# A change to a kernel

A Trainium2 kernel in raw Bass. Each change is traced through the code before it is run; then its result is given, and at the end why.

## The inputs

From the reference program:

~~~python
kernel_name = 'mk_gnn_preln_d1_gnn_r32_d9c630'
~~~

The reference program's inputs, by name, type and shape:

~~~text
x: float32 [500, 256]
src: int32 [16500]
dst: int32 [16500]
edge_attr_128: float32 [16500, 128]
edge_weight: float32 [16500]
L0_gnn_w1: float32 [256, 64]
L0_gnn_b1: float32 [64]
L0_gnn_kw1: float32 [128, 32]
L0_gnn_kb1: float32 [32]
L0_gnn_kw2: float32 [32, 4160]
L0_gnn_kb2: float32 [4160]
L0_gnn_w2: float32 [64, 256]
L0_gnn_b2: float32 [256]
L0_gnn_g_in: float32 [256]
L0_gnn_be_in: float32 [256]
L0_gnn_m_in: float32 [256]
L0_gnn_v_in: float32 [256]
L0_gnn_g_msg: float32 [64]
L0_gnn_be_msg: float32 [64]
L0_gnn_m_msg: float32 [64]
L0_gnn_v_msg: float32 [64]
L0_gnn_g_upd: float32 [64]
L0_gnn_be_upd: float32 [64]
L0_gnn_m_upd: float32 [64]
L0_gnn_v_upd: float32 [64]
L0_gnn_g_out: float32 [256]
L0_gnn_be_out: float32 [256]
L0_gnn_m_out: float32 [256]
L0_gnn_v_out: float32 [256]
~~~

## The kernel

This version passes the check below. Parts that the changes do not touch are left out, as marked.

~~~python
import concourse.bass as bass
from concourse import mybir
from contextlib import ExitStack
N, D, E, H, KH, DE = 500, 256, 16500, 64, 32, 128
P = 128
TILES = -(-E // P)
QT = 4
HT = QT // 2
GQ = 4
GT = QT * GQ
GROUPS = TILES // GT
assert TILES == GROUPS * GT + 1
FQUADS = GROUPS * GQ
QUADS = FQUADS + 1
PAIRS = 2 * FQUADS + 1
HALVES = 4
WIN = 2 * HALVES
C1 = KH + 1
RW = HALVES * C1
# ... lines 20 to 22 left out
AW = N // 2 + HALVES - 1
NC, NP = 4, N // 4
SETTLED = 5
# ... lines 26 to 46 stand in the diff
SETS = 6
# ... lines 48 to 54 stand in the diff
    ACT = mybir.ActivationFunctionType
    AX = mybir.AxisListType
    ds = bass.ds
    table = nc.dram_tensor("m_table", (2 * N, P), fp32).ap()
    with ExitStack() as ctx:
        def sb(name, shape, dt=fp32):
            return ctx.enter_context(nc.sbuf_tensor(name, shape, dt))
        def pb(name, shape, dt=fp32):
            return ctx.enter_context(nc.psum_tensor(name, shape, dt))
# ... lines 64 to 69 stand in the diff
        tile_i = sb("tile_i", [P, TILES], i32)
        ea = sb("ea", [P, LEAD + 1, GT * P])
        ea_last = sb("ea_last", [P, P])
        prm = sb("prm", [P, PARAMS])
        last = PARAMS - H
        w1s, kw1s, colp, we, ident, pcol, pair_sum = (prm[:, a:b] for a, b in (
# ... lines 76 to 84 left out
        w2t_s = sb("w2t_s", [P, 2, P])
        var = sb("var", [P, SETS])
        sd = sb("sd", [P, SETS])
        rs = sb("rs", [P, SETS])
        nt = sb("nt", [P, SETS])
# ... lines 90 to 97 stand in the diff
        mv = sb("mv", [NP, NC, 2])
        lv = sb("lv", [NP, NC])
        lsd = sb("lsd", [NP, NC])
        lrs = sb("lrs", [NP, NC])
        lnt = sb("lnt", [NP, NC])
# ... lines 103 to 109 stand in the diff
        mtab = sb("mtab", [NP, NC, 2, P])
        nid = sb("nid", [P, NC, HT * P], fp16)
        par_i = sb("par_i", [P, TILES], i32)
        tpar_i = sb("tpar_i", [P, TILES], i32)
        par = sb("par", [P, TILES, 2])
        gidx = sb("gidx", [P, TILES], i32)
        base = sb("base", [P, TILES])
        half_f = sb("half_f", [1, TILES - 1 + GT])
        half_i = sb("half_i", [1, TILES - 1 + GT], i32)
        rel = sb("rel", [P, TILES])
        off = rel
        worst = sb("worst", [P, 1])
        bad = sb("bad", [P, 1])
        back_in = sb("back_in", [P, TILES - SETTLED * GT])
        late = sb("late", [P, 1])
        ones = sb("ones", [P, 1])
        root_of_one = sb("root_of_one", [P, 1])
        flag = sb("flag", [1, 1], i32)
        wsel = sb("wsel", [P, TILES, 2, HALVES])
# ... lines 129 to 134 stand in the diff
        rhs = sb("rhs", [P, 2, QT, C1, HALVES])
        am = sb("am", [P, CA, AW])
        idle = sb("idle", [P, 512], bf16)
        updt = lit[:, 0, 0:N // 2]
        usum = lit[:, 1, :].rearrange("p (c b n) -> p c b n", c=2, b=2)
        outs = h[:].rearrange("p (c b) d -> p c b d", b=2)
# ... lines 141 to 147 stand in the diff
        gathered = [sem(f"gathered{i}") for i in range(GQ)]
        dv = sem("dv")
        win_step = sem("win_step")
        cleared = sem("cleared")
        ones_ready = sem("ones_ready")
        idle_ready = sem("idle_ready")
        stats_ready = sem("stats_ready")
# ... lines 155 to 173 stand in the diff
        y_turned = sem("y_turned")
# ... lines 175 to 180 stand in the diff
        back_done = sem("back_done")
        added = sem("added")
        sweep_done = sem("sweep_done")
        first_half_made = sem("first_half_made")
        u_done = sem("u_done")
        halves_copied = sem("halves_copied")
# ... lines 187 to 193 stand in the diff
        out_ready = sem("out_ready")
# ... lines 195 to 201 stand in the diff
        def finish(eng, missed, sweep, ending=None, redo=None):
            with eng.If(missed < 1):
# ... lines 204 to 221 left out
        def _(sp):
# ... lines 223 to 231 left out
            sp.dma_start(ea[:, LEAD, :], ea_t[:, LEAD * GT * P:(LEAD + 1) * GT * P]).then_inc(ea_in[0], 16)
            for g in range(LEAD + 1, GROUPS):
                sp.wait_ge(y_made, YQ_BEFORE + (g - LEAD) * GQ)
                sp.dma_start(ea[:, g % SLOTS, :], ea_t[:, g * GT * P:(g + 1) * GT * P]).then_inc(ea_in[g - LEAD], 16)
                blocks = slice(K_PARTS[g - SLOTS], K_PARTS[g - SLOTS + 1])
                sp.dma_start(kbd[:, blocks, :], kmat[:, blocks, :]).then_inc(ld["k"], 16)
# ... lines 238 to 242 left out
        def _(pool):
            def load_src(part):
                cols = slice(sum(SRC_PARTS[:part]) * HT * P, sum(SRC_PARTS[:part + 1]) * HT * P)
# ... lines 246 to 259 stand in the diff
                    elif not first_sweep:
                        pool.wait_ge(back_done, p0)
                    if not first_sweep:
                        pool.sem_inc(gather_may_start, 1)
                    for t in range(HT if qi < FQUADS else 1):
                        pool.indirect_dma_start(
                            out=sg[:, slot, t, :], out_offset=None, in_=table,
                            in_offset=bass.IndirectOffsetOnAxis(ap=gidx[:, t0 + t:t0 + t + 1].bitcast(u32), axis=0)
                        ).then_inc(gathered[slot], 16)
# ... lines 269 to 274 stand in the diff
        def _(act):
            act.wait_ge(ones_ready, 1)
            nc.scalar.activation(root_of_one[:], ones[:], ACT.Sqrt)
            act.dma_start(xs[rest], x_rows[rest]).then_inc(ld["x"], 16)
            act.dma_start(ends[:], src_dst).then_inc(ld["ends"], 16)
            act.dma_start(tile_i[:], tile_dst.to_broadcast([P, TILES])).then_inc(ld["tile"], 16)
            nc.scalar.copy(am[:, AM_SPLIT:, :], zero[:].unsqueeze(2).to_broadcast([P, CA - AM_SPLIT, AW])
                           ).then_inc(cleared, 1)
            def rectify(number, quads, buf, bank, parts=P, width=QT * P):
                act.wait_ge(y_made, quads)
                nc.scalar.activation(buf[0:parts, 0:width], bank[0:parts, 0:width], ACT.Relu,
                                     bias=kb1c[0:parts]).then_inc(y_rectified, 1)
            def store_r(t0, number, tiles=GT):
                act.wait_ge(y_turned, number + 1)
                if tiles == GT:
                    nc.scalar.copy(rsb[:, ds(t0, GT), :].rearrange("p (j i) c -> p i j c", i=QT),
                                   pr[:, 1, :].rearrange("p (i j c) -> p i j c", i=QT, j=GQ)).then_inc(edge_taken, 1)
# ... lines 292 to 301 stand in the diff
            act.wait_ge(hT_ready, 1)
            for a in range(2):
# ... lines 304 to 312 stand in the diff
            rectify(1, 2 * GQ, yr[:, 1], y_bank(1))
            store_r(0, 0)
            def sweep(s):
                f0, p0, t0 = s * FQUADS, s * PAIRS, s * TILES
                first_sweep = isinstance(s, int)
                def take_r(tile, qi, slot, tiles=QT, first=False):
                    if not first:
                        act.wait_ge(back_done, p0 + 2 * (qi - 3))
                    nc.scalar.copy(rq[:, slot, 0:tiles, 0:KH], rsb[:, ds(tile, tiles), :]).then_inc(r_ready, 1)
                def place_messages(qi, tile, pq, first=False):
# ... lines 323 to 335 stand in the diff
                            place_messages(qi + 1, tile + QT + HT, (q + 1) % 2, first and q == 0)
# ... lines 337 to 342 stand in the diff
                        if edge and q == GQ - 1:
                            store_r(g * GT + LEAD * GT, g + BEFORE)
# ... lines 345 to 362 stand in the diff
                    with act.Fori(GROUPS - LEAD, GROUPS - 1) as g:
                        group(g)
                else:
# ... lines 366 to 376 stand in the diff
                for c in range(2):
                    act.wait_ge(u_done, c + 1)
                    nc.scalar.copy(usum[:, c], pr[:, :, c * P:c * P + NP]).then_inc(halves_copied, 1)
                    act.wait_ge(halves_summed, c + 1)
                    nc.scalar.activation(updt[:, c * NP:(c + 1) * NP], pf[:, c, 0:NP], ACT.Relu,
                                         scale=scl[:, UPD:UPD + 1], bias=bia[:, UPD:UPD + 1]).then_inc(updt_ready, 1)
# ... lines 383 to 387 left out
        def _(dve):
            done = [0]
            def step(ins):
                done[0] += 1
                ins.then_inc(dv, 1)
# ... lines 393 to 402 stand in the diff
            nc.vector.memset(ones_wide[:], 1.0)
            nc.vector.memset(mtab[:], 0.0)
# ... lines 405 to 407 left out
            dve.wait_ge(ld["x"], 32)
            for c in range(NC):
                ins = nc.vector.bn_stats(st[:, c, :], xs[:, c // 2, c % 2, :])
            step(ins)
# ... lines 412 to 425 stand in the diff
            step(nc.vector.tensor_tensor(nt[:], nt[:], scl[:], ALU.mult))
            nc.vector.tensor_tensor(bia[:], colp[:, SETS:2 * SETS], nt[:], ALU.subtract).then_inc(scales_ready, 1)
# ... lines 428 to 430 left out
            for k in ("ends", "tile"):
                dve.wait_ge(ld[k], 16)
# ... lines 433 to 437 left out
            dve.sem_inc(ids_ready, 1)
            step(nc.vector.tensor_single_scalar(tpar_i[:], tile_i[:], 1, op=ALU.bitwise_and))
            step(nc.vector.tensor_tensor(base[:], tile_i[:], tpar_i[:], ALU.subtract))
            nc.vector.tensor_scalar_mul(half_f[:, 0:SETTLED * GT], base[0:1, 0:SETTLED * GT], 0.5)
            step(nc.vector.tensor_scalar(half_f[:, SETTLED * GT:TILES], base[0:1, SETTLED * GT:], 0.5, float(NP),
# ... lines 443 to 448 stand in the diff
                        ins = nc.vector.scalar_tensor_tensor(out=wsel[:, :, b, a], in0=rel[:],
                                                             scalar=float(2 * a + b), in1=we[:],
                                                             op0=ALU.is_equal, op1=ALU.mult)
# ... lines 452 to 477 stand in the diff
                def one_hot(qi, slot, chunks=range(NC), first=False):
                    if chunks[0] == 0 and not first:
                        dve.wait_ge(front_done, f0 + (qi - 3))
                    n, at = len(chunks), slice(chunks[0], chunks[-1] + 1)
                    ins = nc.vector.tensor_tensor(
                        oh[:, slot, at, :],
                        srcb[0:NP, ds(qi * (HT * P), HT * P)].unsqueeze(1).to_broadcast([NP, n, HT * P]),
                        nid[0:NP, at, :], ALU.is_equal)
                    if chunks[-1] == NC - 1:
                        ins.then_inc(onehot_ready, 1)
                def outer(t0, qi, q, h, tiles=HT, first=False):
                    if h == 0:
                        dve.wait_ge(r_ready, q0 + (qi + 1))
                    if not first:
                        dve.wait_ge(back_done, p0 + 2 * (qi - 2) + (h + 1))
# ... lines 493 to 497 left out
                def load_places(t0):
                    dve.reg_load(regs[:], half_i[0:1, ds(t0, GT + 1)])
                def places(first, tiles=QT):
                    return [dve.snap(r, min_val=0, max_val=AW - HALVES) for r in regs[first:first + tiles]]
                def add(place, qi, q, t, first=False):
# ... lines 503 to 509 left out
                    nc.vector.tensor_tensor(win, win, got.rearrange("p (c a) -> p c a", a=HALVES),
                                            ALU.add).then_inc(added, 1)
                def group(g, first=False, last=False):
                    for q in range(GQ):
                        qi, t0 = g * GQ + q, g * GT + q * QT
                        outers = 2 if not last or q < GQ - 2 else 1 if q == GQ - 2 else 0
                        at = places(q * QT)
                        if q == GQ - 1 and not last:
                            load_places(g * GT + GT)
                        for t in range(QT):
                            add(at[t], qi, q, t, first and q == 0)
                            if t % HT == 0 and t // HT < outers:
# ... lines 522 to 546 stand in the diff
                        dve.wait_ge(ld[f"src{part}"], 16)
                    with dve.Fori(2 * part - 1, 2 * part + 1) as g:
# ... lines 549 to 551 left out
                dve.wait_ge(added, a0 + TILES)
            sweep(0)
            dve.sem_inc(sweep_done, 1)
            missed = load_flag(dve)
            def ending():
                dve.wait_ge(xb_ready, 1)
# ... lines 558 to 586 left out
        def _(pe):
            def edge_quad(j, ea_quad, bank, width=QT * P):
                nc.tensor.matmul(bank[j * KH:(j + 1) * KH, 0:width], kw1s, ea_quad, start=True, stop=True,
                                 tile_position=(0, j * KH)).then_inc(y_made, 1)
            def turn(number, buf, parts=P, tiles=QT):
                pe.wait_ge(y_rectified, number + 1)
                if not isinstance(number, int) or number > 0:
                    pe.wait_ge(edge_taken, number)
                for i in range(tiles):
                    ins = nc.tensor.transpose(pr[:, 1, i * P:i * P + parts], buf[0:parts, i * P:(i + 1) * P],
                                              ident[0:parts, 0:parts])
                ins.then_inc(y_turned, 1)
            def early_quads(g, quads):
                for j in quads:
                    if j % 2 == 0:
                        pe.wait_ge(ea_pre[2 * g + j // 2], 16)
                    edge_quad(j, ea[:, g, j * QT * P:(j + 1) * QT * P], y_bank(g))
            def keep_busy(times, bank):
                for i in range(times):
                    nc.tensor.matmul(bank, idle[:, 0:P], idle[:], start=True, stop=True)
# ... lines 607 to 659 stand in the diff
                for i in steps:
                    if i == 0:
                        for b in range(2):
                            for j, (k0, at) in enumerate(((K_EVEN, EVEN_B), (K_ODD, ODD_B))):
                                ins = nc.tensor.matmul(pr[j * H:(j + 1) * H, b, into], kbd[:, k0, :], am[:, at + b, nodes],
# ... lines 665 to 675 left out
            def sweep(s):
                f0, q0, p0 = s * FQUADS, s * QUADS, s * PAIRS
                first_sweep = isinstance(s, int)
                def front(qi, slot, first=False):
                    pe.wait_ge(onehot_ready, f0 + (qi + 1))
# ... lines 681 to 691 stand in the diff
                    pq, slot = q % 2, q % GQ
                    for h in range(-(-tiles // HT)):
# ... lines 694 to 700 stand in the diff
                        pe.wait_ge(rhs_ready, p0 + 2 * qi + (h + 1))
                        if not first:
                            pe.wait_ge(added, s * TILES + QT * (qi - 2) + (h + 1) * HT)
                        bank = pa[:, 2 * pq + h, :]
# ... lines 705 to 710 left out
                        nc.tensor.matmul(bank[:, RW:RW + n * WIN],
                                         rq[:, slot, h * HT:(h + 1) * HT, :].rearrange("p t c -> p (t c)"),
# ... lines 713 to 734 stand in the diff
                        if part == 0:
                            pe.wait_ge(added, SETTLED * GT)
                            pe.wait_ge(edge_taken, EDGE_STEPS)
                            pe.wait_ge(ld["k"], K_LOADS)
                        if part >= 0:
                            ins = update(0, range(part * UPD_PART, (part + 1) * UPD_PART))
                            if part == UPDATES - 1:
# ... lines 742 to 751 stand in the diff
                    for g in range(SETTLED, GROUPS):
                        group(g, last=g == GROUPS - 1, updates=True)
# ... lines 754 to 785 left out
def kernel(x, src, dst, edge_attr_128, edge_weight, **params):
# ... lines 787 to 791 left out
    src, dst, w = np.asarray(src), np.asarray(dst), np.asarray(edge_weight)
    pad = TILES * P - E
    src = np.concatenate([src, np.zeros(pad, src.dtype)])
# ... lines 795 to 807 stand in the diff
    kmat[0:C1, K_EVEN] = kern[:, 0, :]
    kmat[H:H + C1, K_ODD] = kern[:, 0, :]
    w2t = p["w2"].T.reshape(2, P, H).transpose(1, 0, 2)
# ... lines 811 to 816 stand in the diff
                                  np.stack(cols, axis=1), w.reshape(TILES, P).T, np.eye(P, dtype=np.float32),
                                  np.arange(P, dtype=np.float32)[:, None],
                                  np.tile(np.eye(H, dtype=np.float32), (2, 1))], axis=1),
# ... lines 820 to 829 left out
~~~

## The check

Each version is built for the chip and then run in the instruction-level simulator with its race detector on. The run must end, and the outputs must be finite and agree with the reference within bounds. A version can fail by a data race, a semaphore race, a deadlock, NaN or inf, wrong values, a read of memory that it has not written, or a refusal by the build. The simulator fills memory that was never written with NaN and refuses most reads of bytes that still belong to an earlier tile. The race detector takes semaphore waits and drains, with what follows from them, as order. Queue order serves between TensorE's matmuls and transposes, except in the row-tile case below; on another engine it does not order a compute instruction's write after an earlier compute instruction's read, whatever the distance. It also counts as data races, when nothing orders them, two engines on one PSUM bank and 32-partition quadrant, reads included; two matmuls from different row tiles of one tiling mode into one bank and quadrant; and two Pool instructions in which different Q7 cores both read or both write the same 16 partitions, the cores being counted from each operand's start partition. A wait on an engine's compute instruction covers its earlier compute instructions. Most reads of SBUF or PSUM bytes last written under another tensor's name are refused, padding included.

## Change 1, to the kernel above

~~~diff
--- before.py
+++ after.py
@@ -26,21 +26,22 @@
 UPD_PART = 2
 UPDATES = 9
 SWEEPS = -(-N // WIN)
-LEAD = 4
+LEAD = 3
+SPEC = 2
 BEFORE = LEAD + 1
 EDGE_STEPS = BEFORE + GROUPS - LEAD
 SLOTS = LEAD + 1
 FULL_NP = 112
 AM_SPLIT = CA // 2
 K_EVEN, K_ODD, K_BLOCKS = C1, C1 + 1, C1 + 2
-K_PARTS = (0, 12, 24, K_BLOCKS)
+K_PARTS = (0, 9, 18, 27, K_BLOCKS)
 UPD_STEPS = 1 + (C1 + 1) // 2
-WARM_FRONT = 20
+WARM_FRONT = 26
 K_LOADS = 16 * (len(K_PARTS) - 1)
 OUT_AFTER = 6
 YQ_BEFORE = LEAD * GQ + 1
 SRC_PARTS = (2 * GQ,) * 4
-SRC_AFTER = (1, 9, 17)
+SRC_AFTER = (3, 9, 17)
 assert sum(SRC_PARTS) == FQUADS
 BN_EPS = LN_EPS = 1e-5
 MID = (WIN - 1) / 2
@@ -48,7 +49,7 @@
 IN, MSG, UPD, OUT = slice(0, 2), 2, 3, slice(4, 6)
 COLS = 5 * SETS + 1
 PARAMS = 2 * H + KH + COLS + TILES + P + 1 + H
-def gnn_kernel(nc, x, src_row, src_dst, tile_dst, params, ea_t, kmat, w2t, out):
+def gnn_kernel(nc, x, src_row, src_first, src_dst, tile_dst, params, ea_t, kmat, w2t, out):
     fp32, bf16, fp16, i32, u32 = (mybir.dt.float32, mybir.dt.bfloat16, mybir.dt.float16, mybir.dt.int32,
                                   mybir.dt.uint32)
     ALU = mybir.AluOpType
@@ -64,6 +65,7 @@
         def sem(name):
             return ctx.enter_context(nc.semaphore(name))
         xs = sb("xs", [NP, 2, 2, D])
+        srcx = sb("srcx", [P, SPEC * HT * P], fp16)
         srcb = sb("srcb", [P, FQUADS * HT * P], fp16)
         ends = sb("ends", [P, 2, TILES], i32)
         srce, dste = ends[:, 0, :], ends[:, 1, :]
@@ -90,8 +92,9 @@
         scl = sb("scl", [P, SETS])
         bia = sb("bia", [P, SETS])
         w2e = sb("w2e", [P, D])
+        shift = sb("shift", [P, D])
         diag = sb("diag", [P, 2, 2, P])
-        ones_wide = sb("ones_wide", [P, NP])
+        ones_wide = sb("ones_wide", [P, P])
         yr = sb("yr", [P, 2, QT * P])
         zero = sb("zero", [P, 1])
         st = sb("st", [NP, NC, 6])
@@ -103,7 +106,7 @@
         lnb = sb("lnb", [NP, NC])
         h = sb("h", [NP, NC, D])
         lit = sb("lit", [P, 2, N])
-        mt = sb("mt", [H, N])
+        mt = sb("mt", [P, N // 2])
         m3 = sb("m3", [NP, NC, 3, H], bf16)
         mrem = sb("mrem", [NP, NC, H])
         mrem2 = sb("mrem2", [NP, NC, H])
@@ -129,6 +132,7 @@
         wa = sb("wa", [P, TILES, HALVES])
         rsb = sb("rsb", [P, TILES, KH])
         rq = sb("rq", [P, GQ, QT, H])
+        ohx = sb("ohx", [NP, SPEC, NC, HT * P], bf16)
         oh = sb("oh", [NP, GQ, NC, HT * P], bf16)
         sg = sb("sg", [P, GQ, HT, P])
         sm = sb("sm", [P, 2, HT, 2, H])
@@ -141,7 +145,7 @@
         pf = pb("pf", [P, 2, 512])
         pr = pb("pr", [P, 2, 512])
         pa = pb("pa", [P, 4, 512])
-        ld = {k: sem("ld_" + k) for k in ("x", "src0", "src1", "src2", "src3", "ends", "tile", "k", "w2", "prm",
+        ld = {k: sem("ld_" + k) for k in ("x", "first", "src0", "src1", "src2", "src3", "ends", "tile", "k", "w2", "prm",
                                           "ea_last")}
         ea_pre = [sem(f"ea_pre{i}") for i in range(2 * LEAD)]
         ea_in = [sem(f"ea_in{i}") for i in range(GROUPS - LEAD)]
@@ -155,19 +159,22 @@
         roots_ready = sem("roots_ready")
         scales_ready = sem("scales_ready")
         h_ready = sem("h_ready")
+        h_last_ready = sem("h_last_ready")
         hT_ready = sem("hT_ready")
         li_ready = sem("li_ready")
         z_ready = sem("z_ready")
         mt_ready = sem("mt_ready")
         mT_ready = sem("mT_ready")
         m3_ready = sem("m3_ready")
+        mT_again = sem("mT_again")
         mtab_ready = sem("mtab_ready")
         table_sent = sem("table_sent")
         ids_ready = sem("ids_ready")
         bad_ready = sem("bad_ready")
         badsum_ready = sem("badsum_ready")
         flag_ready = sem("flag_ready")
-        index_ready = sem("index_ready")
+        places_ready = sem("places_ready")
+        weights_ready = sem("weights_ready")
         gather_may_start = sem("gather_may_start")
         y_made = sem("y_made")
         y_rectified = sem("y_rectified")
@@ -175,6 +182,7 @@
         edge_taken = sem("edge_taken")
         r_ready = sem("r_ready")
         onehot_ready = sem("onehot_ready")
+        extra_ready = sem("extra_ready")
         front_done = sem("front_done")
         sm_ready = sem("sm_ready")
         rhs_ready = sem("rhs_ready")
@@ -187,7 +195,7 @@
         halves_summed = sem("halves_summed")
         updt_ready = sem("updt_ready")
         diag_ready = sem("diag_ready")
-        out_terms = sem("out_terms")
+        shift_ready = sem("shift_ready")
         xb_ready = sem("xb_ready")
         w2e_ready = sem("w2e_ready")
         out_mm = sem("out_mm")
@@ -195,7 +203,7 @@
         out_sent = sem("out_sent")
         block = ctx.enter_context(nc.Block())
         def y_bank(number):
-            return pa[:, number + 1, :] if number in (1, 2) else pr[:, 0, :]
+            return pa[:, 2, :] if number == 1 else pr[:, 0, :]
         def load_flag(eng):
             eng.wait_ge(flag_ready, 1)
             return eng.value_load(flag[0:1, 0:1], min_val=0, max_val=P)
@@ -246,14 +254,37 @@
                 pool.dma_start(srcb[:, cols], src_row[:, cols].to_broadcast([P, SRC_PARTS[part] * HT * P])
                                ).then_inc(ld[f"src{part}"], 16)
             nc.gpsimd.memset(am[:, 0:AM_SPLIT, :], 0.0).then_inc(cleared, 1)
+            pool.dma_start(srcx[:], src_first.to_broadcast([P, SPEC * HT * P])).then_inc(ld["first"], 16)
             load_src(0)
+            pool.wait_ge(scales_ready, 1)
+            last = NC - 1
+            nc.gpsimd.tensor_scalar(h[:, last, :], xs[:, last // 2, last % 2, :], lrs[:, last:NC], lnb[:, last:NC],
+                                    ALU.mult, ALU.add).then_inc(h_last_ready, 1)
+            pool.wait_ge(h_last_ready, 1)
+            nc.gpsimd.tensor_scalar_max(h[:, last, :], h[:, last, :], 0.0).then_inc(h_last_ready, 1)
+            pool.wait_ge(places_ready, 1)
+            pool.wait_ge(ld["prm"], 16)
+            for a in range(HALVES):
+                for b in range(2):
+                    ins = nc.gpsimd.tensor_scalar(wsel[:, :, b, a], rel[:], float(2 * a + b), None, ALU.is_equal)
+            ins.then_inc(weights_ready, 1)
+            pool.wait_ge(weights_ready, 1)
+            nc.gpsimd.tensor_tensor(wsel[:].rearrange("p t b a -> p t (b a)"), wsel[:].rearrange("p t b a -> p t (b a)"),
+                                    we[:].unsqueeze(2).to_broadcast([P, TILES, WIN]), ALU.mult).then_inc(weights_ready, 1)
+            pool.wait_ge(weights_ready, 2)
+            nc.gpsimd.tensor_tensor(wa[:], wsel[:, :, 0, :], wsel[:, :, 1, :], ALU.add).then_inc(weights_ready, 1)
+            pool.wait_ge(scales_ready, 2)
+            for a in range(2):
+                for j, v in enumerate((scl, bia)):
+                    ins = nc.gpsimd.tensor_scalar_mul(diag[:, j, a, :], ident, v[:, 4 + a:5 + a])
+            ins.then_inc(diag_ready, 1)
             pool.wait_ge(ids_ready, 1)
             def sweep(s):
                 p0 = s * PAIRS
                 first_sweep = isinstance(s, int)
                 if first_sweep:
                     pool.wait_ge(table_sent, 32)
-                for qi in range(QUADS):
+                for qi in range(SPEC if first_sweep else 0, QUADS):
                     slot, t0 = qi % GQ, qi * QT
                     if qi >= GQ:
                         pool.wait_ge(back_done, p0 + (2 * (qi - GQ) + 1))
@@ -269,6 +300,11 @@
                     if first_sweep and qi in SRC_AFTER:
                         load_src(1 + SRC_AFTER.index(qi))
             sweep(0)
+            pool.wait_ge(shift_ready, 1)
+            for c in range(2):
+                ins = nc.gpsimd.tensor_tensor(xs[:, c], xs[:, c], shift[0:NP].unsqueeze(1).to_broadcast([NP, 2, D]),
+                                              ALU.add)
+            ins.then_inc(xb_ready, 1)
             missed = load_flag(pool)
             finish(pool, missed, sweep)
         @block.scalar
@@ -292,10 +328,11 @@
                 else:
                     nc.scalar.copy(rsb[:, t0, :], pr[:, 1, 0:KH]).then_inc(edge_taken, 1)
             act.wait_ge(stats_ready, 1)
-            nc.scalar.activation(lsd[:], lv[:], ACT.Sqrt)
+            nc.scalar.activation(lsd[:], lv[:], ACT.Sqrt).then_inc(roots_ready, 1)
+            act.wait_ge(stats_ready, 2)
             nc.scalar.activation(sd[:], var[:], ACT.Sqrt).then_inc(roots_ready, 1)
             act.wait_ge(scales_ready, 1)
-            for c in range(NC):
+            for c in range(NC - 1):
                 nc.scalar.activation(h[:, c, :], xs[:, c // 2, c % 2, :], ACT.Relu, scale=lrs[:, c:c + 1],
                                      bias=lnb[:, c:c + 1]).then_inc(h_ready, 1)
             act.wait_ge(scales_ready, 2)
@@ -304,9 +341,14 @@
                 nc.scalar.activation(lit[:, a, :], pf[:, a, 0:N], ACT.Relu, scale=scl[:, a:a + 1],
                                      bias=bia[:, a:a + 1]).then_inc(li_ready, 1)
             act.wait_ge(z_ready, 1)
-            nc.scalar.activation(mt[:], pa[0:H, 0, 0:N], ACT.Relu, scale=scl[0:H, MSG:MSG + 1],
-                                 bias=bia[0:H, MSG:MSG + 1]).then_inc(mt_ready, 1)
+            nc.scalar.activation(mt[:], pa[:, 0, 0:N // 2], ACT.Relu, scale=scl[:, MSG:MSG + 1],
+                                 bias=bia[:, MSG:MSG + 1]).then_inc(mt_ready, 1)
             rectify(0, GQ, yr[:, 0], y_bank(0))
+            act.wait_ge(mT_again, 1)
+            mp = pa[0:NP, 3, 0:NC * H].rearrange("p (c k) -> p c k", k=H)
+            for b in range(2):
+                ins = nc.scalar.copy(mtab[:, :, b, b * H:(b + 1) * H], mp)
+            ins.then_inc(mtab_ready, 1)
             act.wait_ge(mtab_ready, 1)
             for part in (full, rest):
                 act.dma_start(table_rows[part], mtab_rows[part]).then_inc(table_sent, 16)
@@ -323,13 +365,23 @@
                     act.wait_ge(front_done, f0 + (qi + 1))
                     if not first:
                         act.wait_ge(back_done, p0 + 2 * (qi - 1))
+                    if first_sweep and isinstance(qi, int) and qi < SPEC:
+                        for t in range(HT):
+                            for b in range(2):
+                                nc.scalar.activation(sg[:, qi, t, b * H:(b + 1) * H], pf[:, pq, (HT + t) * H:(HT + t + 1) * H],
+                                                     ACT.Copy, scale=par[:, qi * QT + t:qi * QT + t + 1, b])
                     for t in range(HT):
                         for b in range(2):
                             ins = nc.scalar.activation(sm[:, pq, t, b, :], pf[:, pq, t * H:(t + 1) * H], ACT.Copy,
                                                        scale=par[:, ds(tile + t, 1), b])
                     ins.then_inc(sm_ready, 1)
-                def group(g, first=False, last=False, edge=False):
-                    act.wait_ge(edge_taken, g + BEFORE if edge else EDGE_STEPS)
+                    if first_sweep and isinstance(qi, int) and qi == SPEC:
+                        nc.scalar.copy(w2e[:], pf[:, pq, D:2 * D]).then_inc(w2e_ready, 1)
+                    if first_sweep and isinstance(qi, int) and qi == SPEC + 1:
+                        nc.scalar.copy(shift[:], pf[:, pq, D:2 * D]).then_inc(shift_ready, 1)
+                        nc.scalar.copy(flag[:], pf[0:1, pq, D - 1:D]).then_inc(flag_ready, 1)
+                def group(g, first=False, last=False, edge=False, early=False):
+                    act.wait_ge(edge_taken, 2 if early else g + BEFORE if edge else EDGE_STEPS)
                     for q in range(GQ):
                         qi, tile = g * GQ + q, g * GT + q * QT
                         if not (last and q == GQ - 1):
@@ -337,6 +389,11 @@
                         if not (last and q == GQ - 1):
                             take_r(tile + 2 * QT, qi + 2, (q + 2) % GQ, 1 if last and q == GQ - 2 else QT,
                                    first and q < 2)
+                        if early and q == 0:
+                            rectify(LEAD, YQ_BEFORE, yr[:, 1], y_bank(LEAD), KH, P)
+                            store_r((LEAD - 1) * GT, LEAD - 1)
+                        if early and q == 1:
+                            store_r(TILES - 1, LEAD, 1)
                         if edge and q == 2:
                             act.wait_ge(y_turned, g + BEFORE)
                             rectify(g + BEFORE, g * GQ + (YQ_BEFORE + GQ), yr[:, 1], y_bank(0))
@@ -345,18 +402,11 @@
                 act.wait_ge(edge_taken, 1 if first_sweep else EDGE_STEPS)
                 for q in range(2):
                     take_r(q * QT, q, q, first=True)
-                if first_sweep:
-                    for g in range(2, LEAD):
-                        rectify(g, (g + 1) * GQ, yr[:, g % 2], y_bank(g))
-                        store_r((g - 1) * GT, g - 1)
-                    rectify(LEAD, YQ_BEFORE, yr[:, 0], y_bank(LEAD), KH, P)
                 place_messages(0, HT, 0, first=True)
                 if first_sweep:
-                    store_r((LEAD - 1) * GT, LEAD - 1)
-                    store_r(TILES - 1, LEAD, 1)
-                    act.wait_ge(out_terms, 1)
-                    nc.scalar.copy(w2e[:], pa[:, 3, 0:D]).then_inc(w2e_ready, 1)
-                group(0, first=True, edge=first_sweep)
+                    rectify(2, 3 * GQ, yr[:, 0], y_bank(2))
+                    store_r(GT, 1)
+                group(0, first=True, edge=first_sweep, early=first_sweep)
                 if first_sweep:
                     with act.Fori(1, GROUPS - LEAD) as g:
                         group(g, edge=True)
@@ -366,11 +416,7 @@
                     with act.Fori(1, GROUPS - 1) as g:
                         group(g)
                 group(GROUPS - 1, last=True)
-            for a in range(2):
-                for j, v in enumerate((scl, bia)):
-                    ins = nc.scalar.activation(diag[:, j, a, :], ident, ACT.Copy, scale=v[:, 4 + a:5 + a])
-            ins.then_inc(diag_ready, 1)
-            act.wait_ge(index_ready, 1)
+            act.wait_ge(ids_ready, 1)
             sweep(0)
             missed = load_flag(act)
             def ending():
@@ -393,10 +439,9 @@
                 dve.wait_ge(dv, done[0])
             def inverse_root(r, s, v, t):
                 step(nc.vector.reciprocal(r, s))
-                step(nc.vector.tensor_tensor(t, r, r, ALU.mult))
+                step(nc.vector.scalar_tensor_tensor(out=t, in0=r, scalar=-0.5, in1=r, op0=ALU.mult, op1=ALU.mult))
                 step(nc.vector.tensor_tensor(t, t, v, ALU.mult))
-                step(nc.vector.tensor_scalar(t, t, -0.5, 1.5, ALU.mult, ALU.add))
-                step(nc.vector.tensor_tensor(r, r, t, ALU.mult))
+                step(nc.vector.scalar_tensor_tensor(out=r, in0=t, scalar=1.5, in1=r, op0=ALU.add, op1=ALU.mult))
             nc.vector.memset(idle[:], 0.0).then_inc(idle_ready, 1)
             nc.vector.memset(zero[:], 0.0)
             nc.vector.memset(ones[:], 1.0).then_inc(ones_ready, 1)
@@ -412,14 +457,15 @@
             for c in range(NC):
                 ins = nc.vector.bn_aggr(mv[:, c, :], st[:, c, :])
             step(ins)
-            step(nc.vector.tensor_scalar_add(lv[:], mv[:, :, 1], LN_EPS))
+            nc.vector.tensor_scalar_add(lv[:], mv[:, :, 1], LN_EPS).then_inc(stats_ready, 1)
             dve.wait_ge(ld["prm"], 16)
             nc.vector.tensor_scalar_add(var[:], colp[:, 3 * SETS:4 * SETS], BN_EPS).then_inc(stats_ready, 1)
             dve.wait_ge(roots_ready, 1)
-            dve.wait_ge(stats_ready, 1)
+            dve.wait_ge(stats_ready, 2)
             inverse_root(lrs[:], lsd[:], lv[:], lnt[:])
-            step(nc.vector.tensor_tensor(lnb[:], mv[:, :, 0], lrs[:], ALU.mult))
-            nc.vector.tensor_scalar_mul(lnb[:], lnb[:], -1.0).then_inc(scales_ready, 1)
+            nc.vector.scalar_tensor_tensor(out=lnb[:], in0=mv[:, :, 0], scalar=-1.0, in1=lrs[:], op0=ALU.mult,
+                                           op1=ALU.mult).then_inc(scales_ready, 1)
+            dve.wait_ge(roots_ready, 2)
             inverse_root(rs[:], sd[:], var[:], nt[:])
             step(nc.vector.tensor_tensor(scl[:], colp[:, 0:SETS], rs[:], ALU.mult))
             step(nc.vector.tensor_tensor(nt[:], colp[:, 2 * SETS:3 * SETS], colp[:, 4 * SETS:5 * SETS], ALU.subtract))
@@ -443,6 +489,7 @@
                                          ALU.mult, ALU.max))
             step(nc.vector.tensor_copy(half_i[:], half_f[:]))
             step(nc.vector.tensor_tensor(rel[:], dste[:], base[:], ALU.subtract))
+            dve.sem_inc(places_ready, 1)
             def slot_weights():
                 for a in range(HALVES):
                     for b in range(2):
@@ -452,26 +499,25 @@
                 return ins
             def half_weights():
                 return nc.vector.tensor_tensor(wa[:], wsel[:, :, 0, :], wsel[:, :, 1, :], ALU.add)
-            step(slot_weights())
-            dve.wait_ge(mT_ready, 1)
-            mp = pa[0:NP, 1, 0:NC * H].rearrange("p (c k) -> p c k", k=H)
-            nc.vector.tensor_copy(mtab[:, :, 0, 0:H], mp)
-            nc.vector.tensor_copy(mtab[:, :, 1, H:P], mp).then_inc(mtab_ready, 1)
-            step(nc.vector.tensor_copy(m3[:, :, 0, :], mp))
-            step(nc.vector.tensor_tensor(mrem[:], mp, m3[:, :, 0, :], ALU.subtract))
-            step(nc.vector.tensor_copy(m3[:, :, 1, :], mrem[:]))
-            step(nc.vector.tensor_tensor(mrem2[:], mrem[:], m3[:, :, 1, :], ALU.subtract))
-            nc.vector.tensor_copy(m3[:, :, 2, :], mrem2[:]).then_inc(m3_ready, 1)
-            half_weights().then_inc(index_ready, 1)
-            step(nc.vector.tensor_scalar_add(off[:], rel[:], -MID))
-            step(nc.vector.tensor_tensor(off[:], off[:], off[:], ALU.mult))
-            step(nc.vector.reduce_max(worst[:], off[:], AX.X))
-            nc.vector.tensor_scalar(back_in[:], base[:, SETTLED * GT:], float(2 * NP), None, ALU.is_lt)
-            step(nc.vector.tensor_scalar(bad[:], worst[:], MID * MID + 0.5, None, ALU.is_gt))
-            step(nc.vector.reduce_max(late[:], back_in[:], AX.X))
-            nc.vector.tensor_tensor(bad[:], bad[:], late[:], ALU.max).then_inc(bad_ready, 1)
+            def make_m3():
+                dve.wait_ge(mT_ready, 1)
+                mp = pa[0:NP, 1, 0:NC * H].rearrange("p (c k) -> p c k", k=H)
+                nc.vector.tensor_copy(m3[:, :, 0, :], mp).then_inc(m3_ready, 1)
+                dve.wait_ge(m3_ready, 1)
+                step(nc.vector.tensor_tensor(mrem[:], mp, m3[:, :, 0, :], ALU.subtract))
+                nc.vector.tensor_copy(m3[:, :, 1, :], mrem[:]).then_inc(m3_ready, 1)
+                dve.wait_ge(m3_ready, 2)
+                step(nc.vector.tensor_tensor(mrem2[:], mrem[:], m3[:, :, 1, :], ALU.subtract))
+                nc.vector.tensor_copy(m3[:, :, 2, :], mrem2[:]).then_inc(m3_ready, 1)
+            def mark_misses():
+                step(nc.vector.tensor_scalar_add(off[:], rel[:], -MID))
+                step(nc.vector.tensor_tensor(off[:], off[:], off[:], ALU.mult))
+                step(nc.vector.reduce_max(worst[:], off[:], AX.X))
+                nc.vector.tensor_scalar(back_in[:], base[:, SETTLED * GT:], float(2 * NP), None, ALU.is_lt)
+                step(nc.vector.tensor_scalar(bad[:], worst[:], MID * MID + 0.5, None, ALU.is_gt))
+                step(nc.vector.reduce_max(late[:], back_in[:], AX.X))
+                nc.vector.tensor_tensor(bad[:], bad[:], late[:], ALU.max).then_inc(bad_ready, 1)
             regs = [dve.alloc_register(f"half{t}") for t in range(GT + 1)]
-            dve.wait_ge(cleared, 2)
             def sweep(s):
                 f0, q0, p0, a0 = s * FQUADS, s * QUADS, s * PAIRS, s * TILES
                 first_sweep = isinstance(s, int)
@@ -522,25 +568,34 @@
                                 outer(t0 + 2 * QT, qi + 2, q + 2, t // HT, HT if outers == 2 else 1)
                             if t % HT == 1 and not last:
                                 one_hot(qi + GQ, q, range(t - 1, t + 1))
-                if first_sweep:
-                    dve.wait_ge(ld["src0"], 16)
-                for q in range(2):
-                    one_hot(q, q, first=True)
-                if first_sweep:
-                    dve.wait_ge(badsum_ready, 1)
-                    nc.vector.tensor_copy(flag[:], pa[0:1, 0, 0:1]).then_inc(flag_ready, 1)
-                for q in range(2, GQ):
-                    one_hot(q, q, first=True)
-                for q in range(2):
+                def extra_one_hot(q):
+                    nc.vector.tensor_tensor(
+                        ohx[:, q], srcx[0:NP, q * HT * P:(q + 1) * HT * P].unsqueeze(1).to_broadcast([NP, NC, HT * P]),
+                        nid[0:NP], ALU.is_equal).then_inc(extra_ready, 1)
+                def first_outers(q):
                     for h in range(2):
                         outer(q * QT, q, q, h, first=True)
-                load_places(0)
                 if first_sweep:
-                    dve.wait_ge(w2e_ready, 1)
-                    ob = pa[0:NP, 3, D:2 * D].unsqueeze(1).to_broadcast([NP, 2, D])
-                    for c in range(2):
-                        ins = nc.vector.tensor_tensor(xs[:, c], xs[:, c], ob, ALU.add)
-                    ins.then_inc(xb_ready, 1)
+                    dve.wait_ge(ld["first"], 16)
+                    dve.wait_ge(ld["src0"], 16)
+                    for q in range(SPEC):
+                        extra_one_hot(q)
+                        one_hot(q, q, first=True)
+                    make_m3()
+                    dve.wait_ge(weights_ready, 3)
+                    load_places(0)
+                    first_outers(0)
+                    one_hot(2, 2, first=True)
+                    first_outers(1)
+                    one_hot(3, 3, first=True)
+                    mark_misses()
+                    dve.wait_ge(cleared, 2)
+                else:
+                    for q in range(GQ):
+                        one_hot(q, q, first=True)
+                    for q in range(2):
+                        first_outers(q)
+                    load_places(0)
                 group(0, first=True)
                 for part in range(1, len(SRC_PARTS)):
                     if first_sweep:
@@ -607,53 +662,45 @@
             pe.wait_ge(idle_ready, 1)
             keep_busy(WARM_FRONT, pa[:, 3, :])
             pe.wait_ge(ld["prm"], 16)
-            for c in range(NC):
-                pe.wait_ge(h_ready, c + 1)
+            for i, c in enumerate((0, 1, NC - 1, 2)):
+                if c == NC - 1:
+                    pe.wait_ge(h_last_ready, 2)
+                else:
+                    pe.wait_ge(h_ready, c + 1)
                 for a in range(2):
                     ins = nc.tensor.transpose(pf[:, a, c * NP:(c + 1) * NP], h[:, c, a * P:(a + 1) * P],
                                               ident[0:NP, 0:NP])
             ins.then_inc(hT_ready, 1)
             for a in range(2):
                 pe.wait_ge(li_ready, a + 1)
-                ins = nc.tensor.matmul(pa[0:H, 0, 0:N], w1s[:, a * H:(a + 1) * H], lit[:, a, :], start=a == 0, stop=a == 1)
+                for b in range(2):
+                    ins = nc.tensor.matmul(pa[b * H:(b + 1) * H, 0, 0:N // 2], w1s[:, a * H:(a + 1) * H],
+                                           lit[:, a, b * (N // 2):(b + 1) * (N // 2)], start=a == 0, stop=a == 1,
+                                           tile_position=(0, b * H))
             ins.then_inc(z_ready, 1)
             early_quads(0, range(GQ))
+            def turn_m(bank):
+                for c in range(NC):
+                    rows, cols = slice(c // 2 * H, (c // 2 + 1) * H), slice(c % 2 * NP, (c % 2 + 1) * NP)
+                    ins = nc.tensor.transpose(bank[0:NP, c * H:(c + 1) * H], mt[rows, cols], ident[rows, rows])
+                return ins
             pe.wait_ge(mt_ready, 1)
-            for c in range(NC):
-                ins = nc.tensor.transpose(pa[0:NP, 1, c * H:(c + 1) * H], mt[:, c * NP:(c + 1) * NP],
-                                          ident[0:H, 0:H])
-            ins.then_inc(mT_ready, 1)
+            turn_m(pa[:, 1, :]).then_inc(mT_ready, 1)
+            turn_m(pa[:, 3, :]).then_inc(mT_again, 1)
             early_quads(1, range(GQ))
             turn(0, yr[:, 0])
-            for g in range(2, LEAD):
-                if g == 3:
-                    pe.wait_ge(y_rectified, 1)
-                early_quads(g, (0, 1))
-                if g == LEAD - 1:
-                    pe.wait_ge(bad_ready, 1)
-                    nc.tensor.matmul(pa[0:1, 0, 0:1], bad[:], ones[:], start=True, stop=True).then_inc(badsum_ready, 1)
-                if g < LEAD - 1:
-                    early_quads(g, (2, 3))
-                    turn(g - 1, yr[:, (g - 1) % 2])
-            pe.wait_ge(m3_ready, 1)
-            def end_early_edge_layer():
-                early_quads(LEAD - 1, (2, 3))
-                turn(LEAD - 2, yr[:, LEAD % 2])
-                pe.wait_ge(y_rectified, LEAD)
-                pe.wait_ge(ld["ea_last"], 16)
-                edge_quad(0, ea_last[:], y_bank(LEAD), P)
-                turn(LEAD - 1, yr[:, (LEAD - 1) % 2])
-                turn(LEAD, yr[:, 0], KH, 1)
-            def out_layer_terms():
+            def out_layer_scale():
                 pe.wait_ge(diag_ready, 1)
                 pe.wait_ge(ld["w2"], 16)
                 for a in range(2):
-                    cols = slice(a * P, (a + 1) * P)
-                    nc.tensor.matmul(pa[:, 3, cols], w2t_s[:, a, :], diag[:, 0, a, :], start=True, stop=True)
+                    nc.tensor.matmul(pf[:, SPEC % 2, D + a * P:D + (a + 1) * P], w2t_s[:, a, :], diag[:, 0, a, :],
+                                     start=True, stop=True)
+            def out_layer_shift():
                 for a in range(2):
-                    cols = slice(D + a * P, D + (a + 1) * P)
-                    ins = nc.tensor.matmul(pa[0:NP, 3, cols], ones_wide[:], diag[:, 1, a, :], start=True, stop=True)
-                ins.then_inc(out_terms, 1)
+                    nc.tensor.matmul(pf[:, (SPEC + 1) % 2, D + a * P:D + (a + 1) * P], ones_wide[:], diag[:, 1, a, :],
+                                     start=True, stop=True)
+                pe.wait_ge(bad_ready, 1)
+                nc.tensor.matmul(pf[0:1, (SPEC + 1) % 2, D - 1:D], bad[:], ones[:], start=True, stop=True)
             def update(half, steps):
                 nodes = slice(half * NP, (half + 1) * NP)
                 into = slice(half * P, half * P + NP)
@@ -681,11 +728,22 @@
                     if not first:
                         pe.wait_ge(sm_ready, f0 + (qi - 1))
                     pq = slot % 2
-                    for t in range(HT):
+                    spec = first_sweep and isinstance(qi, int) and qi < SPEC
+                    if spec:
+                        pe.wait_ge(extra_ready, qi + 1)
+                    if first_sweep and isinstance(qi, int) and qi == SPEC:
+                        out_layer_scale()
+                    if first_sweep and isinstance(qi, int) and qi == SPEC + 1:
+                        out_layer_shift()
+                    for part in range(3):
+                        if first_sweep and first:
+                            pe.wait_ge(m3_ready, part + 1)
+                    for t in range(QT if spec else HT):
+                        made = oh[:, slot] if t < HT else ohx[:, qi]
                         for c in range(NC):
                             for part in range(3):
                                 ins = nc.tensor.matmul(pf[:, pq, t * H:(t + 1) * H],
-                                                       oh[:, slot, c, t * P:(t + 1) * P], m3[:, c, part, :],
+                                                       made[:, c, t % HT * P:(t % HT + 1) * P], m3[:, c, part, :],
                                                        start=c == 0 and part == 0, stop=c == NC - 1 and part == 2)
                     ins.then_inc(front_done, 1)
                 def back(g, qi, q, tiles=QT, first=False):
@@ -694,7 +752,11 @@
                         n = min(tiles, HT)
                         if h == 0:
                             visits = (g + 1) * (16 * HT) if tiles == QT else GROUPS * 16 * HT + 16
-                            pe.wait_ge(gathered[slot], s * (GROUPS * 16 * HT + 16 * (slot == 0)) + visits)
+                            visits -= 16 * HT if slot < SPEC else 0
+                            if first_sweep and qi < SPEC:
+                                pe.wait_ge(sm_ready, qi + 1)
+                            else:
+                                pe.wait_ge(gathered[slot], s * (GROUPS * 16 * HT + 16 * (slot == 0)) + visits)
                             pe.wait_ge(r_ready, q0 + (qi + 1))
                         else:
                             pe.wait_ge(sm_ready, f0 + (qi + 1))
@@ -713,22 +775,26 @@
                                          wsel[:, ds(g * GT + (q * QT + h * HT), n), :, :]
                                          .rearrange("p t b a -> p (t b a)"),
                                          start=True, stop=True).then_inc(back_done, 1)
-                def group(g, first=False, last=False, edge=False, updates=False):
+                def group(g, first=False, last=False, edge=False, updates=False, early=False):
                     for q in range(GQ):
                         qi = g * GQ + q
                         if not (last and q == GQ - 1):
                             front(qi + 1, (q + 1) % GQ, first=first and q == 0)
+                        if early and q == 0:
+                            pe.wait_ge(y_rectified, LEAD)
+                            pe.wait_ge(ld["ea_last"], 16)
+                            edge_quad(0, ea_last[:], y_bank(LEAD), P)
+                            turn(LEAD - 1, yr[:, (LEAD - 1) % 2])
                         if edge:
                             if q == 1:
                                 pe.wait_ge(y_rectified, g + BEFORE)
                                 pe.wait_ge(ea_in[g], 16)
                                 for j in range(GQ):
                                     edge_quad(j, ea[:, (g + LEAD) % SLOTS, j * QT * P:(j + 1) * QT * P], y_bank(0))
+                            if early and q == 1:
+                                turn(LEAD, yr[:, 1], KH, 1)
                             if q == GQ - 1:
                                 turn(g + BEFORE, yr[:, 1])
-                        if first_sweep and first and q == 1:
-                            pe.wait_ge(w2e_ready, 1)
-                            pe.wait_ge(xb_ready, 1)
                         back(g, qi, q, first=first and q < 2)
                         part = (g - SETTLED) * GQ + q - 2 if updates else -1
                         part = -1 if part >= UPDATES else part
@@ -742,10 +808,10 @@
                                 ins.then_inc(first_half_made, 1)
                 front(0, 0, first=True)
                 if first_sweep:
-                    end_early_edge_layer()
-                    out_layer_terms()
-                    pe.wait_ge(flag_ready, 1)
-                group(0, first=True, edge=first_sweep)
+                    pe.wait_ge(y_rectified, 1)
+                    early_quads(2, range(GQ))
+                    turn(1, yr[:, 1])
+                group(0, first=True, edge=first_sweep, early=first_sweep)
                 if first_sweep:
                     for g in range(1, SETTLED):
                         group(g, edge=g < GROUPS - LEAD)
@@ -795,13 +861,12 @@
     dst = np.concatenate([dst, np.repeat(dst[-1:], pad)])
     w = np.concatenate([w, np.zeros(pad, w.dtype)])
     kern = np.concatenate([p["kw2"], p["kb2"][None]]).reshape(C1, H + 1, H)
-    wide = lambda v: np.concatenate([v, np.zeros(P - H, v.dtype)])
     twice = lambda v: np.concatenate([v, v])
     none = np.zeros(P, np.float32)
     cols = [c for k in ("g", "be", "m", "v") for c in
-            (p[k + "_in"][:P], p[k + "_in"][P:], wide(p[k + "_msg"]), twice(p[k + "_upd"]),
+            (p[k + "_in"][:P], p[k + "_in"][P:], twice(p[k + "_msg"]), twice(p[k + "_upd"]),
              p[k + "_out"][:P], p[k + "_out"][P:])]
-    cols += [none, none, wide(p["b1"]), none, p["b2"][:P], p["b2"][P:], np.tile(p["kb1"], GQ)]
+    cols += [none, none, twice(p["b1"]), none, p["b2"][:P], p["b2"][P:], np.tile(p["kb1"], GQ)]
     kmat = np.zeros((P, K_BLOCKS, H), kern.dtype)
     for b in range(2):
         kmat[b * H:(b + 1) * H, 0:C1] = kern[:, 1:, :].transpose(2, 0, 1)
@@ -811,6 +876,7 @@
     arrays = {
         "x": np.asarray(x),
         "src_row": src[:FQUADS * QT * P].reshape(FQUADS, 2, HT * P)[:, 1].reshape(1, -1),
+        "src_first": src[:SPEC * QT * P].reshape(SPEC, 2, HT * P)[:, 0].reshape(1, -1),
         "src_dst": np.stack([src.reshape(TILES, P).T, dst.reshape(TILES, P).T], axis=1),
         "tile_dst": dst[None, ::P],
         "params": np.concatenate([p["w1"].reshape(2, P, H).transpose(1, 0, 2).reshape(P, 2 * H), p["kw1"],
~~~

### Trace

1. The hunks in order.
 - Constants: LEAD 4→3, SPEC=2, K_PARTS gains an entry, WARM_FRONT 26, SRC_AFTER (3,9,17).
 - Signature: `src_first`. SBUF: new `srcx`, `shift`, `ohx`; `ones_wide` [P,P]; `mt` [P,N//2].
 - Semaphores: new `h_last_ready`, `mT_again`, `places_ready`, `weights_ready`, `extra_ready`, `shift_ready`; `index_ready` and `out_terms` removed. `y_bank(1)` is `pa[:,2]`, all others `pr[:,0]`.
 - Pool: loads `srcx`, computes h's last chunk, `wsel`, `wa`, `diag`, and adds `shift` to `xs`; gathers start at qi=2.
 - ACT: roots split, three h chunks, `mt` on 128 partitions, `mtab` copies, speculative `sg`, `w2e`, `shift`, `flag`, early edge work.
 - DVE: `make_m3`, `mark_misses`, `extra_one_hot`. PE: column-tiled z, `turn_m` twice, scale and shift terms in pf, early edges.
 - Host: `twice` for msg and b1, and `src_first`.

2. Constants. TILES = ceil(16500/128) = 129, GT = 8, GROUPS = 16, FQUADS = 64, QUADS = 65; QT = 4, HT = 2, GQ = 4... GT = QT*GQ = 16, so GROUPS = 8 and 8·16+1 = 129 holds. FQUADS = 32, QUADS = 33. SRC_PARTS sums to 32. SLOTS = 4, EDGE_STEPS = 4+8−3 = 9. Edge numbers: 0..2 early, 3 the last tile, then 4..8. Loads on sp: g = 4..7, with `K_PARTS[g - SLOTS]` g−4 = 0..3, four parts, five entries. K_LOADS = 64. Closed. The wait is `YQ_BEFORE + (g-3)*4` = 13+4(g−3): for g=4, 17 y_made counts, so group 3's quads (which read slot 3) are included; slot g%4=0 was read by group 0, earlier. Closed.

3. Edge banks. `early_quads(0)` writes pr[:,0]; group 1 writes pa[:,2]; group 2 writes pr[:,0] after `y_rectified >= 1`; number 3 writes pr[:,0] after `y_rectified >= 3`; number 4 (g=0 edge) waits `y_rectified, g + BEFORE` = 4. ACT rectifies 0,1,2,3 in that order, then g+4. ACT: rectify(0), mtab, rectify(1), store_r(0), then rectify(2), store_r(1), then early q==0 rectify(3), store_r(2), q==1 store_r(3), q==2 rectify(4), q==3 store_r(g+4). PE: turn(0) after early_quads(1); then front(0), early_quads(2), turn(1), then front(1), edge 3, turn(2), back(0), front(2), edge 4, turn(3), and so on. turn(n) waits `y_rectified >= n+1` and `edge_taken >= n`.
 - turn(2): needs y_rectified 3 and edge_taken 2. store_r(1) is issued after rectify(2). Met.
 - Buffers: yr[:,0], yr[:,1], yr[:,0] (rectify 2), yr[:,1] (rectify 3), and turns read the same: turn(1, yr[:,1]), turn(2, yr[:,0]) since (LEAD−1)%2 = 0, turn(3, yr[:,1]). Rewriting yr[:,0] at rectify(2) comes after store_r(0), which waited y_turned 1. rectify(3) writes yr[:,1] after store_r(1) waited y_turned 2. rectify(4) writes yr[:,1] after store_r(3) waited y_turned 4. Ordered.
 - Bank pa[:,2]: next used by back with pq=1, qi=1, after `edge_taken`-linked waits. rectify(1) read it; turn(1) waited y_rectified 2. Ordered on PE.

4. ACT's first pass. `place_messages(0)` waits front_done 1; front(0) waits onehot_ready, extra_ready and m3_ready 3. DVE gives these in order: extra(0), one_hot(0), extra(1), one_hot(1), make_m3. `make_m3` waits mT_ready. Does DVE's earlier code wait on ACT sweep work? No printed line does. `ids_ready` is incremented before. `weights_ready >= 3` comes from Pool, which waits h_last_ready, places_ready, prm, then scales_ready 2 later; no cycle.

5. Pool's queue. `pool.wait_ge(scales_ready, 1)` reads `lrs`, `lnb`, `xs`; scales_ready 1 is raised by DVE's lnb instruction, which follows waits on ld x (both x loads). Ordered. The Relu wait is on h_last_ready 1. `wsel` writes: eight is_equal instructions to disjoint elements, the last raising weights_ready 1; each Pool core works on its own partitions from start 0. The wait covers the earlier ones by the stated check. The product is in place: `wsel` and `we` broadcast to [P,TILES,8]; input rearranged `(b a)` is contiguous. `rel` is needed by places_ready, raised by `dve.sem_inc` after `step`, which waits. `rel` shares storage with `off`, rewritten in `mark_misses` after `weights_ready >= 3`. Ordered.
 - diag: `scales_ready >= 2`; `bia` complete by that increment, `scl` earlier by step. `ident` in prm; Pool waited prm. `lrs[:, last:NC]` spans NP partitions; `h` as well. Closed.
 - `pool.wait_ge(ids_ready, 1)` then `table_sent`.

6. Does Pool's order cause a deadlock? Pool's gathers start at qi=2. slots 2,3 for qi=2,3; qi=4 waits back_done 1, and qi=5 back_done 3. qi=4 is slot 0 overwriting `sg[:,0]`, read by PE back(0) half 0: back_done 1 suffices. ACT wrote sg[:,0] and PE waited sm_ready 1; transitive. Is the DMA write after ACT's write ordered? Via back_done. Closed.
 - SRC_AFTER 3 loads part 1 at qi=3 and waits nothing printed; srcb columns of part 1 are untouched before. Closed.

7. Gather counts. Slot 0 sees qi=4,8,...,28 and 32: visits for group g are (g+1)·32 − 32 = g·32. g=1: 32, two DMAs of 16. Final qi=32: 8·32+16−32 = 240 against 7·32+16 = 240. Slot 2: (g+1)·32. Matches. In the redo sweep: s·(8·32+16·(slot==0)) + visits with visits reduced 32: first sweep gives slot 0 8·32+16−32, second adds 32 per group. At s=1, g=0: 272+32−32 = 272 and 240+32 = 272. Matches.
 - `first_sweep and qi < SPEC` with qi a loop expression: PE's g loop is `for g in range(1, SETTLED)`, python. For g in an unseen dynamic loop the comparison is guarded by `first_sweep` only; the printed first-sweep loops on PE use python ranges. Closed.

8. Speculative sg. front(qi<2) writes pf[:,pq,t*H] for t=0..3: columns 0..255. ACT copies from `(HT+t)*H`, tiles t of qi, scaled by `par[:, qi*QT+t, b]`. Which tiles does oh hold? `src_row` takes half 1 (t=2,3) and `src_first` half 0. ACT's sm uses tile+QT+HT−QT, i.e. offset HT. So sg holds tiles 0,1. With a gathered path: sg[:, slot, t, :] is the table row of `2N`, parity chosen, 128 wide with zeros; `mtab[:, :, b, b*H:(b+1)*H]` gives b-dependent placement. par[...,b] zero or one puts H in half b. Same format. Does `tile+QT+HT` for qi+1 agree? Yes.
 - sm_ready increments once per quad, after sg copies in ACT order; "a wait on an engine's compute instruction covers its earlier compute instructions". PE waits qi+1. Closed.

9. pf extra columns. pf[:,0] quads use 0..255; out_layer_scale writes pf[:,0,256:512] in front(2) after `sm_ready >= qi−1 = 1`, so ACT's place_messages(0) read is finished. Then ACT copies w2e at qi=2 after sm activations, `pf[:, pq, D:2*D]`, waiting front_done 3. But the sm_ready increment of qi=2 precedes the w2e copy. front(4) writes pf[:,0] after `sm_ready >= 3`, which does not cover the copy.

10. Is there another order from that w2e copy to front(4)? front(4) is issued in PE group 0 at q=3 (qi=3). Waits before it: back(0), back(1), back(2). back(2) h=0 waits r_ready 3, and h=1 sm_ready 3; the added waits come from DVE. edge g=0 at q==1 waits y_rectified 4, `turn(LEAD)` waits edge_taken 3. At q==3 the order in the code is front(4) first, then turn(4). So which ACT instruction after w2e has PE waited on before front(4)? ACT in group 0: q=0: place_messages(1), then take_r(2), rectify(3), store_r(2); q=1: place_messages(2) which ends with w2e, then take_r(3) raising r_ready 4, store_r(3) raising edge_taken 4; q=2: place_messages(3), take_r(4), rectify(4). PE before front(4): at q=2, front(3) (waits sm_ready 2, onehot 4), back(2): r_ready 3, sm_ready 3, rhs_ready p0+2·2+2 = 6, added.

11. Could rhs_ready 6 carry it? rhs_ready comes from DVE outer. DVE's `outer(h=0)` waits `r_ready, q0+(qi+1)`; for qi=2 that is r_ready 3, raised by take_r(2), before w2e. outer for qi=3 waits r_ready 4, but rhs_ready 7 is needed only by back(3), after front(4). The wait for back(2) takes 6. front(4) also waits `onehot_ready >= 5`. one_hot(4) is DVE's group 0 q=0, with `one_hot(qi+GQ, q, ...)` at t%2==1: chunks 0–1 at t=1, chunks 2–3 at t=3, raising onehot 5. DVE at q=0 does outers for qi=2. So onehot 5 precedes outer(3), which is in q=1. No wait on r_ready 4 there.
 - The added wait in back(2): `QT*(qi-2)+(h+1)*HT` = 4 at h=1, that is adds of qi=0 only. DVE's adds 3 and 4 lie in q=0, before outer(3). Not carried.
 - front(3) waits onehot 4 and sm_ready 2; `out_layer_shift` waits bad_ready, from DVE before group 0. Nothing from ACT at or after the w2e copy.
 - PE's edge work at q=1 waits y_rectified 4: rectify(3) is at ACT q=0, before. turn(3) waits edge_taken 3, store_r(2) at q=0, also before.

12. So no printed wait orders the w2e copy of pf[:,0,256:512] before front(4)'s matmuls into pf[:,0,0:128]: same bank, quadrants 0–3. The PSUM page says ScalarE read against TensorE write of one bank and quadrant collides even with disjoint columns. Is the copy possibly reached by some ACT-side limit? front(4) follows sm_ready 3, then back(2)'s h=1 matmuls, then front(4) directly; the copy runs directly after the sm activations.

13. The remaining wait lines inside back and front are left out (lines 705–710 and 694–700 show only what is printed). In front, printed fully: onehot_ready, sm_ready, extra, m3. The left-out 705–710 of back sit after `bank = ...` and look like matmuls; nothing is known of waits there. The same question for shift: it is followed by `flag` and shift copies of pf[:,1] after sm_ready 4; front(5) at PE group 1 q=0 waits sm_ready 4. Before that PE runs back(3) (r_ready 4) and turn(4), which waits y_rectified 5. rectify(4) is issued by ACT at q==2, after place_messages(3) and its shift and flag copies. That orders the shift pair. For w2e the like event is take_r(3) or store_r(3), r_ready 4, edge_taken 4, and PE asks for those only in back(3) and turn(4), both after front(4).

14. Re-check of the ACT order: in `group`, `if not (last ...)` then `place_messages(qi + 1, ...)`. With q=1, qi+1=2 = SPEC, so the w2e copy is at q=1. And rectify(4) at q=2. PE's front(4) is at q=3, and PE's q=2 iteration has no edge wait. The suspicion stands: between `ins.then_inc(sm_ready, 1)` and the copy there is no increment that PE awaits; PE's front(4) `pe.wait_ge(sm_ready, f0 + (qi - 1))` is 3 exactly.

15. Other places. z: two matmuls in column tiles 0 and 64, K=128, quadrants differ; `start` per tile clears only its quadrants. `turn_m` uses rows 64..127 with identity at the same rows: row tiles 0 and 64 both write pa[:,1] and quadrants 0–3. c=0,1 come from row tile 0 and c=2,3 from row tile 64, 64-row tiling mode, output partitions 0..124. The PSUM page says different row tiles must not write one bank at once; the check counts "two matmuls from different row tiles of one tiling mode into one bank and quadrant", and queue order does not serve across row tiles.

16. Does any line separate c=1 from c=2 in `turn_m`? The loop `for c in range(NC)` has no wait: `nc.tensor.transpose(bank[0:NP, c * H:...], mt[rows, cols], ident[rows, rows])`. With 64 partitions contracted at start 0 and 64, these are row tiles (0,·) and (64,·) of the 64-row mode, both into pa[:,1] quadrants 0–3. That is a conflict on every schedule, met at the start, well ahead of step 12's case.

17. Weighing. The two faults agree in class: unordered accesses to one PSUM bank. First met is `turn_m`'s pair of row tiles in pa[:,1], repeated in pa[:,3]; second, `nc.scalar.copy(w2e[:], ...)` against front(4). No deadlock, wrong count or uninitialised read came out of the places traced. The forecast is a data race, with the doubt that the detector may find either pair spaced out by unseen lines.

Verdict before the run: it fails with a data race (chance of passing: 8 in 100).

### Result

The version failed with a data race.

~~~text
PsumBankConflict: PSUM bank conflict (core 0): PE WRITE(pa) and the earlier PE WRITE(pa) both use PSUM bank 5, partitions 0-31, and nothing orders them: the earlier instruction is PE instruction #44 and engine PE is only synchronized with PE instructions through #38. PSUM collision: two Tensor Engine matmuls from different row tiles (stationary operands at SBUF partitions 0 and 64, tiling mode 64x128) write the same PSUM bank quadrant (partitions 0-124 and 0-124) without ordering. The PE array runs different row tiles of one tiling mode concurrently; on trn2 this is NRT error 1004 (PSUM_COLLISION) at 4 or more fp32 columns per matmul and silently wrong sums at 1-2 columns.
Prior Instruction I-4958 :  PE Matmult out=[dt.float32@pa_set+576:[[2048, 125], [1, 64]]] in=[dt.float32@prm_set+320:[[513, 64], [1, 64]], dt.float32@mt_set+125:[[250, 64], [1, 125]]] start_tensor_calc=True stop_tensor_calc=True is_transpose=True tile_size=(64, 128) tile_position=(0, 0) 
Current Instruction I-4959 :  PE Matmult out=[dt.float32@pa_set+640:[[2048, 125], [1, 64]]] in=[dt.float32@prm_set+33216:[[513, 64], [1, 64]], dt.float32@mt_set+16000:[[250, 64], [1, 125]]] start_tensor_calc=True stop_tensor_calc=True is_transpose=True tile_size=(64, 128) tile_position=(64, 0) 
~~~

## Trying a fix

Step 16 found it: `turn_m`'s c=1 transpose (pa_set+576, row tile 0) and c=2 (pa_set+640, row tile 64) share bank 5, unordered. A completion wait must separate the halves in both calls. Steps 12 to 14 need `w2e_ready` before `front(4)`.

~~~diff
--- before.py
+++ after.py
@@ -168,4 +168,5 @@
         m3_ready = sem("m3_ready")
         mT_again = sem("mT_again")
+        m_half_turned = sem("m_half_turned")
         mtab_ready = sem("mtab_ready")
         table_sent = sem("table_sent")
@@ -680,12 +681,15 @@
             ins.then_inc(z_ready, 1)
             early_quads(0, range(GQ))
-            def turn_m(bank):
+            def turn_m(bank, number):
                 for c in range(NC):
+                    if c == NC // 2:
+                        ins.then_inc(m_half_turned, 1)
+                        pe.wait_ge(m_half_turned, number)
                     rows, cols = slice(c // 2 * H, (c // 2 + 1) * H), slice(c % 2 * NP, (c % 2 + 1) * NP)
                     ins = nc.tensor.transpose(bank[0:NP, c * H:(c + 1) * H], mt[rows, cols], ident[rows, rows])
                 return ins
             pe.wait_ge(mt_ready, 1)
-            turn_m(pa[:, 1, :]).then_inc(mT_ready, 1)
-            turn_m(pa[:, 3, :]).then_inc(mT_again, 1)
+            turn_m(pa[:, 1, :], 1).then_inc(mT_ready, 1)
+            turn_m(pa[:, 3, :], 2).then_inc(mT_again, 1)
             early_quads(1, range(GQ))
             turn(0, yr[:, 0])
@@ -736,4 +740,6 @@
                     if first_sweep and isinstance(qi, int) and qi == SPEC + 1:
                         out_layer_shift()
+                    if first_sweep and isinstance(qi, int) and qi == SPEC + 2:
+                        pe.wait_ge(w2e_ready, 1)
                     for part in range(3):
                         if first_sweep and first:
~~~

Counts 1 and 2 of `m_half_turned` cover row tile 0 before row tile 64 writes the same bank; the two calls use different banks. `w2e_ready` rises after `front(2)` and `back(0)`, both issued before `front(4)`, so that wait cannot close a cycle. One semaphore and no memory is added. The main risk is a further race in left-out lines, such as the ending, which the early stop hid. Chance of passing: 77 in 100.

The patched version passed the check.

The simulator and its race detector report no race in the patched program; nothing was run on a chip. The patch cures the fault: a completion wait now stands between row tile 0 and row tile 64 in both `turn_m` calls. It gives up the overlap of the two row tiles, once per call. The `w2e_ready` wait orders the second place, the `w2e` copy before `front(4)`, but no run tested it alone or showed a race there.

## Why change 1 failed

The Trainium skill's PSUM page gives the rule: different row tiles may not write one PSUM bank at the same time, and software must order them. Before the change, `mt` was `[H, N]`, so all four transposes used one row tile, where queue order suffices. The hazard is real on the chip: the page measured error 1004 at 4 or more columns, and each transpose here writes 64.

The trace in hindsight. The forecast of a data race was right. Steps 15 and 16 decided it. False: step 2's "GT = 8, GROUPS = 16, FQUADS = 64, QUADS = 65"; QT·GQ = 16 gives 16, 8, 32, 33, as the step itself then says. False: step 17's doubt that either pair might be "spaced out by unseen lines", as far as it concerns the reported pair; `turn_m` is printed whole, with no wait in it. False: step 13's "The remaining wait lines inside back and front are left out"; `front` is printed whole, lines 694 to 700 stand in the diff, and of `back` only lines 705 to 710 are missing.

The second fault, the `w2e` copy out of `pf[:, 0]` against front(4), is likely real but was never reported: the first run stopped before it, and the patched version makes front(4) wait for `w2e_ready`. Steps 10 to 13 rest partly on left-out lines of `back`, `outer` and `add`, and the runs do not settle them. Step 13's ordering of the shift copy holds, by rectify(4) and turn(4), and the patched version passes with no wait added there. The clash in `pa[:, 3]` was not reached in the failing run; the patched version orders it as well.

To carry over. When matmuls or transposes of one tiling mode take their operands from different row tiles, as when a result is split over partitions 0–63 and 64–127 and the halves are transposed separately, check whether they write one PSUM bank and quadrant with no wait between. When a block moves scratch results into a live bank, check that the bank's next writer waits for the copy out.
